# Order of the GpSimd stages within a self-attention slot: y-low row duplication and probability scaling

A Trainium2 kernel in raw Bass, reviewed for correctness before it was run.

## The reference

~~~python
import numpy as np
import jax
import jax.numpy as jnp
def _softmax(x, axis=-1):
    return jax.nn.softmax(x, axis=axis)
def _gelu(x):
    return jax.nn.gelu(x, approximate=True)
def _silu(x):
    return jax.nn.silu(x)
def _sigmoid(x):
    return jax.nn.sigmoid(x)
def _layernorm(x, axis=-1, eps=1e-05):
    m = jnp.mean(x, axis=axis, keepdims=True)
    v = jnp.var(x, axis=axis, keepdims=True)
    return (x - m) / jnp.sqrt(v + eps)
def _scatter_add(tgt, idx, src, axis=0):
    return tgt.at[idx].add(src)
def _segment_sum(src, seg, n):
    return jax.ops.segment_sum(src, seg, n)
kernel_name = 'mk_decoder_postln_d1_seqx_r4_22a964'
def setup_inputs(seed: int=0):
    np.random.seed(seed)
    _w = jnp.asarray
    def _rec_inputs():
        import jax
        import jax.numpy as jnp
        _rk = jax.random.key(seed)
        x = 7.22e-05 + 1 * jax.random.normal(jax.random.fold_in(_rk, 1), (32, 256, 256), jnp.float32)
        _lenS = 256 - jax.random.randint(jax.random.fold_in(_rk, 7), (32,), 0, max(1, 256 // 4) + 1, jnp.int32)
        _lenS2 = 120 - jax.random.randint(jax.random.fold_in(_rk, 8), (32,), 0, max(1, 120 // 4) + 1, jnp.int32)
        _ctx_1024P = jax.random.normal(jax.random.fold_in(_rk, 11), (32, 16, 256), jnp.float32)
        _ctx_1024c = jax.random.dirichlet(jax.random.fold_in(_rk, 511), 0.3 * jnp.ones((16,), jnp.float32), (32, 120))
        _ctx_1024t = jnp.einsum('bsk,bkd->bsd', _ctx_1024c, _ctx_1024P)
        _ctx_1024t = _ctx_1024t * jax.lax.rsqrt(jnp.mean(jnp.square(_ctx_1024t)) + 1e-12) * 0.953939
        ctx_1024 = 4.13588e-05 + 0.999923 * (_ctx_1024t + 0.3 * jax.random.normal(jax.random.fold_in(_rk, 611), (32, 120, 256), jnp.float32))
        return (x, ctx_1024)
    x, ctx_1024 = _rec_inputs()
    def _L0_attn_setup():
        import jax, jax.numpy as jnp
        import numpy as np
        B, T, C = (2, 512, 256)
        H, L = (16, 72)
        D_HEAD = C // H
        key = jax.random.key(seed)
        ks = jax.random.split(key, 7)
        s = 0.02
        return {'x': jax.random.normal(ks[0], (B, T, C), dtype=jnp.float32), 'latent_w': jax.random.normal(ks[1], (C, L), dtype=jnp.float32) * s, 'latent_b': jax.random.normal(ks[2], (L,), dtype=jnp.float32) * s, 'Wd_w': jax.random.normal(ks[3], (H, C, L), dtype=jnp.float32) * s, 'Wd_b': jax.random.normal(ks[4], (H, L), dtype=jnp.float32) * s, 'out_w': jax.random.normal(ks[5], (H * L, C), dtype=jnp.float32) * s, 'out_b': jax.random.normal(ks[6], (C,), dtype=jnp.float32) * s}
    _L0_attn_all = _L0_attn_setup()
    _L0_attn_in = {k: v for k, v in _L0_attn_all.items() if k in ('latent_w', 'latent_b', 'Wd_w', 'Wd_b', 'out_w', 'out_b')}
    del _L0_attn_all
    def _L0_xattn_setup():
        import jax, jax.numpy as jnp
        import numpy as np
        key = jax.random.key(seed)
        ks = jax.random.split(key, 7)
        B, S, D, H, Dh = (4, 512, 256, 16, 64)
        return {'query_input': jax.random.normal(ks[0], (B, S, D), jnp.float32), 'key_input': jax.random.normal(ks[1], (B, S, D), jnp.float32), 'value_input': jax.random.normal(ks[2], (B, S, D), jnp.float32), 'Wq': jax.random.normal(ks[3], (D, H, Dh), jnp.float32) * 0.03, 'Wk': jax.random.normal(ks[4], (D, H, Dh), jnp.float32) * 0.03, 'Wv': jax.random.normal(ks[5], (D, H, Dh), jnp.float32) * 0.03, 'Wo': jax.random.normal(ks[6], (H, Dh, D), jnp.float32) * 0.03}
    _L0_xattn_all = _L0_xattn_setup()
    _L0_xattn_in = {k: v for k, v in _L0_xattn_all.items() if k in ('Wq', 'Wk', 'Wv', 'Wo')}
    del _L0_xattn_all
    def _L0_ffn_setup():
        import jax, jax.numpy as jnp
        import numpy as np
        B, S, D = (4, 1024, 256)
        E, F_EXP = (16, 512)
        F_C = 2.0
        F_SH = 512
        key = jax.random.key(seed)
        ks = jax.random.split(key, 8)
        s = 0.02
        return {'hidden_states': jax.random.normal(ks[0], (B, S, D), jnp.float32), 'gate_w': jax.random.normal(ks[1], (E, D), jnp.float32) * s, 'Wg': jax.random.normal(ks[2], (E, F_EXP, D), jnp.float32) * s, 'Wu': jax.random.normal(ks[3], (E, F_EXP, D), jnp.float32) * s, 'Wd': jax.random.normal(ks[4], (E, D, F_EXP), jnp.float32) * s, 'Ws_g': jax.random.normal(ks[5], (F_SH, D), jnp.float32) * s, 'Ws_u': jax.random.normal(ks[6], (F_SH, D), jnp.float32) * s, 'Ws_d': jax.random.normal(ks[7], (D, F_SH), jnp.float32) * s}
    _L0_ffn_all = _L0_ffn_setup()
    _L0_ffn_in = {k: v for k, v in _L0_ffn_all.items() if k in ('gate_w', 'Wg', 'Wu', 'Wd', 'Ws_g', 'Ws_u', 'Ws_d')}
    del _L0_ffn_all
    return {'x': x, 'ctx_1024': ctx_1024, 'L0_attn_latent_w': _L0_attn_in['latent_w'], 'L0_attn_latent_b': _L0_attn_in['latent_b'], 'L0_attn_Wd_w': _L0_attn_in['Wd_w'], 'L0_attn_Wd_b': _L0_attn_in['Wd_b'], 'L0_attn_out_w': _L0_attn_in['out_w'], 'L0_attn_out_b': _L0_attn_in['out_b'], 'L0_xattn_Wq': _L0_xattn_in['Wq'], 'L0_xattn_Wk': _L0_xattn_in['Wk'], 'L0_xattn_Wv': _L0_xattn_in['Wv'], 'L0_xattn_Wo': _L0_xattn_in['Wo'], 'L0_ffn_gate_w': _L0_ffn_in['gate_w'], 'L0_ffn_Wg': _L0_ffn_in['Wg'], 'L0_ffn_Wu': _L0_ffn_in['Wu'], 'L0_ffn_Wd': _L0_ffn_in['Wd'], 'L0_ffn_Ws_g': _L0_ffn_in['Ws_g'], 'L0_ffn_Ws_u': _L0_ffn_in['Ws_u'], 'L0_ffn_Ws_d': _L0_ffn_in['Ws_d']}
def reference(x, ctx_1024, L0_attn_latent_w, L0_attn_latent_b, L0_attn_Wd_w, L0_attn_Wd_b, L0_attn_out_w, L0_attn_out_b, L0_xattn_Wq, L0_xattn_Wk, L0_xattn_Wv, L0_xattn_Wo, L0_ffn_gate_w, L0_ffn_Wg, L0_ffn_Wu, L0_ffn_Wd, L0_ffn_Ws_g, L0_ffn_Ws_u, L0_ffn_Ws_d):
    import jax
    import jax.numpy as jnp
    def _L0_attn_ref(x, latent_w, latent_b, Wd_w, Wd_b, out_w, out_b):
        import jax, jax.numpy as jnp
        import numpy as np
        B, T, C = (2, 512, 256)
        H, L = (16, 72)
        D_HEAD = C // H
        b, t, c = x.shape
        h = Wd_w.shape[0]
        d_head = c // h
        Wdkv = x @ latent_w + latent_b
        q = jnp.einsum('btc,hcl->bhtl', x, Wd_w) + Wd_b[None, :, None, :]
        scores = jnp.einsum('bhtl,bsl->bhts', q, Wdkv) / jnp.asarray(np.sqrt(d_head), dtype=x.dtype)
        causal = jnp.tril(jnp.ones((t, t), dtype=bool))
        scores = jnp.where(causal[None, None, :, :], scores, -jnp.inf)
        attn = jax.nn.softmax(scores, axis=-1)
        y = jnp.einsum('bhts,bsl->bhtl', attn, Wdkv)
        z = jnp.transpose(y, (0, 2, 1, 3)).reshape(b, t, h * Wdkv.shape[-1])
        return z @ out_w + out_b
    def _L0_xattn_ref(query_input, key_input, value_input, Wq, Wk, Wv, Wo):
        import jax, jax.numpy as jnp
        import numpy as np
        q = jnp.einsum('bsd,dhk->bshk', query_input, Wq)
        k = jnp.einsum('bsd,dhk->bshk', key_input, Wk)
        v = jnp.einsum('bsd,dhk->bshk', value_input, Wv)
        depth = Wq.shape[-1]
        q = q * depth ** (-0.5)
        logits = jnp.einsum('bthk,bfhk->bhft', k, q)
        weights = jax.nn.softmax(logits, axis=-1)
        ctx = jnp.einsum('bhft,bthk->bfhk', weights, v)
        return jnp.einsum('bfhk,hkd->bfd', ctx, Wo)
    def _L0_ffn_ref(hidden_states, gate_w, Wg, Wu, Wd, Ws_g, Ws_u, Ws_d):
        import jax, jax.numpy as jnp
        import numpy as np
        B, S, D = (4, 1024, 256)
        E, F_EXP = (16, 512)
        F_C = 2.0
        F_SH = 512
        b, s, d = hidden_states.shape
        e = gate_w.shape[0]
        cap = int(s * F_C / e)
        logits = jnp.einsum('bsd,ed->bse', hidden_states, gate_w)
        scores = jax.nn.softmax(logits, axis=-1).transpose(0, 2, 1)
        topk_w, topk_idx = jax.lax.top_k(scores, cap)
        x_tok = jnp.take_along_axis(hidden_states[:, None, :, :], topk_idx[..., None], axis=2)
        g = jnp.einsum('becd,efd->becf', x_tok, Wg)
        u = jnp.einsum('becd,efd->becf', x_tok, Wu)
        h = jax.nn.gelu(g, approximate=False) * u
        eo = jnp.einsum('becf,edf->becd', h, Wd) * topk_w[..., None]
        offs = (jnp.arange(b) * s)[:, None, None]
        flat_idx = (topk_idx + offs).reshape(-1)
        flat = jnp.zeros((b * s, d), hidden_states.dtype)
        flat = flat.at[flat_idx].add(eo.reshape(-1, d))
        out = flat.reshape(b, s, d)
        gs = jnp.einsum('bsd,fd->bsf', hidden_states, Ws_g)
        us = jnp.einsum('bsd,fd->bsf', hidden_states, Ws_u)
        shared = jnp.einsum('bsf,df->bsd', jax.nn.gelu(gs, approximate=False) * us, Ws_d)
        return out + shared
    x = _layernorm(x + _L0_attn_ref(x, L0_attn_latent_w, L0_attn_latent_b, L0_attn_Wd_w, L0_attn_Wd_b, L0_attn_out_w, L0_attn_out_b), axis=-1)
    x = _layernorm(x + _L0_xattn_ref(x, ctx_1024, ctx_1024, L0_xattn_Wq, L0_xattn_Wk, L0_xattn_Wv, L0_xattn_Wo), axis=-1)
    x = _layernorm(x + _L0_ffn_ref(x, L0_ffn_gate_w, L0_ffn_Wg, L0_ffn_Wu, L0_ffn_Wd, L0_ffn_Ws_g, L0_ffn_Ws_u, L0_ffn_Ws_d), axis=-1)
    return x
_drawn_inputs = setup_inputs
def setup_inputs(seed=0):
    import zlib
    import numpy as np
    out = dict(_drawn_inputs(seed))
    spreads = {}
    factors = {'L0_attn_latent_b': 4.507,
     'L0_attn_Wd_w': 6.584,
     'L0_attn_Wd_b': 22.455,
     'L0_attn_out_b': 2.781,
     'L0_xattn_Wq': 2.877,
     'L0_xattn_Wk': 2.884,
     'L0_ffn_gate_w': 8.0,
     'L0_ffn_Wg': 8.0,
     'L0_ffn_Wu': 8.0,
     'L0_ffn_Wd': 8.0,
     'L0_ffn_Ws_g': 8.0,
     'L0_ffn_Ws_u': 8.0,
     'L0_ffn_Ws_d': 8.0}
    for name, (base, spread) in spreads.items():
        noise = np.random.default_rng([zlib.crc32(name.encode()), seed]).standard_normal(out[name].shape)
        drawn = base * np.exp(spread * noise) if base else spread * noise
        out[name] = jnp.asarray(drawn.astype(out[name].dtype))
    for name, factor in factors.items():
        out[name] = (out[name] * factor).astype(out[name].dtype)
    return out
~~~

## The kernel before

This version passed the check below.

Parts that the change does not touch are left out, as marked.

~~~python
from collections import namedtuple
from contextlib import ExitStack
import numpy as np
import concourse.bass as bass
from concourse import mybir
F32 = mybir.dt.float32
F32R = mybir.dt.float32r
U32 = mybir.dt.uint32
ALU = mybir.AluOpType
ACT = mybir.ActivationFunctionType
AXIS = mybir.AxisListType
P = 128
B, T, C = 32, 256, 256
H, L = 16, 72
S, DH = 120, 64
E, F = 16, 512
CAP = int(T * 2.0 / E)
KC = C // P
TT = T // P
NP = H // 2
SEQS = 4
BODY = SEQS * NP
BODIES = B // SEQS
RING = 4
FT = F // P
GB = P // E
NG = B // GB
REST = 2 * L - P
AT = 96
GATHERS = B * CAP // P
N_W = 2 * KC * F + F // P * C
WD_PARTS = 4
EPS = 1e-5
MASKED = -3e38
SELF_SCALE = float(C // H) ** -0.5
CROSS_SCALE = float(DH) ** -0.5
# ... lines 37 to 53 left out
def upto_two(J, b, per=1, more=0):
    return J * (2 * per) + (per * (b + 1) + more)
def at_most(count, most):
    return min(count, most) if isinstance(count, int) else count
def step_exists(J, g):
# ... lines 59 to 75 left out
def two(pe, out, stat_hi, stat_lo, mov_hi, mov_lo, start, stop):
    pe.matmul(out, stat_hi, mov_hi, start=start, stop=False, skip_group_check=True)
    rows = slice(0, AT + REST)
    return pe.matmul(out, stat_lo[rows], mov_lo[rows], start=False, stop=stop, skip_group_check=True)
Engines = namedtuple("Engines", "sync gpsimd tensor scalar vector")
class Alloc:
# ... lines 82 to 85 left out
    def sb(self, name, shape, dt=F32):
        return self.ctx.enter_context(self.nc.sbuf_tensor(f"{self.tag}_{name}", shape, dt))
    def split(self, name, shape):
        return self.sb(name + "_hi", shape, F32R), self.sb(name + "_lo", shape, F32R)
    def sem(self, name):
        self.sems.append(self.nc.alloc_semaphore(name=f"{self.tag}_{name}"))
# ... lines 92 to 97 left out
QT = H * L // P
DIRECT = 6
OW_RING = 3
SA_BODY = 32
QUAD = 4
Y_RING = 6
GAP = AT - L
SA_BODIES = B * NP // SA_BODY
SA_GROUPS = SA_BODY // (2 * NP)
GROUP = 2 * NP
GROUPS = B // 2
def upto_slot(J, g, per=1, more=0):
    return J * (SA_BODY * per) + (per * (g + 1) + more)
def upto_group(J, c, per=1, more=0):
# ... lines 112 to 116 left out
def upto_quad(J, g, per=1):
    return J * (SA_BODY // (2 * QUAD) * per) + per * (g // (2 * QUAD) + 1)
def packed(g):
    return g // QUAD % 2 == 1
def y_at(J, g):
    return (SA_BODY * J + g) % Y_RING
def slot_exists(J, g):
    return not isinstance(J, int) or 0 <= SA_BODY * J + g < B * NP
def group_exists(J, c):
# ... lines 126 to 134 left out
def moves(piece):
    _, first, end, _ = piece
    return 1 + (end > REST) + (first < REST)
TILE_MOVES = [sum(moves(piece) for piece in pieces(j)) for j in range(QT)]
def moved(J, t):
# ... lines 140 to 142 left out
CROSS = ("wv", "wk", "wq", "wo")
W_COLS = 512
W_PIECES = KC * H * DH // W_COLS
class CrossAhead:
    def __init__(self, al, first):
# ... lines 148 to 153 left out
        with ExitStack() as lent:
            self.w = {n: tuple(lent.enter_context(al.nc.sbuf_tensor(f"cross_{n}_{part}", self.shapes[n], F32R)) for part in ("hi", "lo"))
# ... lines 156 to 163 left out
def self_attention(nc, al, bank, ident, cross, d):
# ... lines 165 to 180 left out
    with ExitStack() as first:
        first.enter_context(nc.sbuf_tensor("sa_between", [P, (RING + 4) * 2 * 3 * P - 2 * KC * DIRECT * P], F32))
        wh_hi, wh_lo = (first.enter_context(nc.sbuf_tensor(f"sa_wh_{n}", [P, KC, DIRECT * P], F32R)) for n in ("hi", "lo"))
        wd_raw = first.enter_context(nc.sbuf_tensor("sa_wd_raw", [P, KC, H * L], F32))
        lw_raw = first.enter_context(nc.sbuf_tensor("sa_lw_raw", [P, KC, P], F32))
        wh_raw = first.enter_context(nc.sbuf_tensor("sa_wh_raw", [P, KC, DIRECT * P], F32))
        used = KC * (H * L + P + DIRECT * P)
        first.enter_context(nc.sbuf_tensor("sa_below", [P, 2 * (RING + Y_RING) * T - used], F32))
        ow_raw = first.enter_context(nc.sbuf_tensor("sa_ow_raw", [P, OW_RING, 2, 2 * C], F32))
    prob = al.sb("prob", [P, RING, 2, 3 * P])
    pT_hi, pT_lo = al.split("pT", [P, 2, 2, 3 * P])
    y_hi, y_lo = al.sb("y_hi", [P, RING, 2, T], F32R), al.sb("y_lo", [P, Y_RING, 2, T], F32R)
    res = al.sb("res", [P, 2, TT, C])
    x1 = al.sb("x1", [P, 2, TT, C])
# ... lines 195 to 198 left out
    Q, SC, TR, PV, O = bank[0], bank[1:3], bank[3:5], bank[5], bank[6:8]
    HEAD = Q, O[1], *TR, O[0], PV
# ... lines 201 to 221 left out
    kv_tr, kvhi_done, kv_done = al.sem("kv_tr"), al.sem("kvhi_done"), al.sem("kv_done")
    ydup_done = al.sem("ydup_done")
    y_in = al.sem("y_in")
    q_mm, qhi_done, qlo_done = al.sem("q_mm"), al.sem("qhi_done"), al.sem("qlo_done")
    s_mm, s_read, exp_done = al.sem("s_mm"), al.sem("s_read"), al.sem("exp_done")
    inv_done, p_done = al.sem("inv_done"), al.sem("p_done")
    p_tr, pThi_done, pTlo_done = al.sem("p_tr"), al.sem("pThi_done"), al.sem("pTlo_done")
    pv_mm, yhi_done, ylo_done = al.sem("pv_mm"), al.sem("yhi_done"), al.sem("ylo_done")
    st_done, mv_done, ve_done, rstd_done, x1_done = (
        al.sem("st_done"), al.sem("mv_done"), al.sem("ve_done"), al.sem("rstd_done"), al.sem("x1_done"))
    spare_dve, spare_pool, spare_sp = cross.spare["dve"], cross.spare["pool"], cross.spare["sp"]
    def wd_part(n):
        return slice(n * H * L // WD_PARTS, (n + 1) * H * L // WD_PARTS)
    def wh_part(n):
        return slice(n * 2 * P, (n + 1) * 2 * P)
    KV_MM, KV_TR = 0, 1
    Q_SLOT, Q_SLOT_FIRST = (2, 3, 5, 6, 8, 9, 11, 12, 14), (None, None, None, 6, 8, 10, 12, 13, 14)
    HEAD_SLOT = (1, 2, 7)
    SPLITS = ("lw", None), ("wh", 0), ("wh", 1), ("wd", 1), ("wh", 2), ("wd", 2), ("wd", 3), ("wd", 0)
    SPLIT_SLOT = {2: 0, 3: 2, 4: 3, 5: 6, 6: 8, 7: 9}
    SPLIT_LO_SLOT = {2: 0, 3: 2, 4: 3, 5: 7, 6: 9, 7: 10}
    SPLIT_BEFORE = {3: 4, 4: 6, 5: 6, 6: 7, 7: 7, 8: 7, QT: 8}
    X_NEXT, X_SPLIT = 3, (8, 11)
    WARM, CONST = 9, 11
    SL, IL, TL, PL, OL = 6, 7, 8, 10, 12
    LAST = GROUP - 2
    RES_IN, RES = (GROUP + 4, GROUP + 5), (GROUP + 6, GROUP + 9)
    X1_LATE, READ_LAST = 2 * GROUP + 7, 2 * GROUP - 2
    READ, STATS, RSTD, X1 = (LAST + OL + 1, LAST + OL + 2), (GROUP + 14, 2 * GROUP + 2), (GROUP + 15, 2 * GROUP + 3), (2 * GROUP + 2, 2 * GROUP + 5)
    STAGE_FROM, STAGE_STEP = 40, 6
    sthi_done, stlo_done = Later(owhi_done, NP), Later(ow_done, 2 * NP)
    WV_IN, WK_IN, WQ_HI_IN, WQ_LO_IN, WO_IN = 0, 1, 2, 4, 6
    OW_LOAD, OW_HI = {3: 6, 4: 13, 5: 15, 6: 17, 7: 19}, (4, 10, 12, 14, 16, 18, 20, 22)
# ... lines 255 to 271 left out
    def sync(sp):
# ... lines 273 to 330 left out
        def slot(J, m):
# ... lines 332 to 350 left out
            if t is not None and group_exists(J, c):
                j = t % QT
                need_alone(sp, qlo_done, upto_tile(J, t), spare_sp)
                need(sp, s_mm, upto_slot(J, c * GROUP + 2 * (pieces(j)[-1][0] // 2 - RING) + 1, 2))
                for h, lo, end, row in pieces(j):
                    if skipped(J, t, h):
# ... lines 357 to 359 left out
                    sp.dma_start(f32(q[lo:end, r, hh]), f32(q_tile[row:row + n, t % 2])).then_inc(landed, 16)
                    if end > REST:
                        at = max(lo, REST)
                        sp.dma_start(f32(q[L + at - REST:L + end - REST, r, hh, 0]),
                                     f32(q_tile[row + at - lo:row + n, t % 2, 0])).then_inc(landed, 16)
                    if lo < REST:
                        to = min(end, REST)
                        sp.dma_start(f32(q[AT + lo:AT + to, r, hh, 1]), f32(q_tile[row:row + to - lo, t % 2, 0])).then_inc(landed, 16)
            g = m - PL
            if slot_exists(J, g) and packed(g) and g % QUAD == 1:
                y, n, r = y_at(J, g - 1), y_at(J, g + 1), (g - 1) % RING
                need_alone(sp, ylo_done, upto_slot(J, g), spare_sp)
                need(sp, o_mm, upto_slot(J, g - 2))
                for to, rows, frm in ((y_lo[L:AT, y:y + 2, 1], slice(0, GAP), y_lo), (y_lo[L:AT, n:n + 2, 0], slice(GAP, 2 * GAP), y_lo),
                                      (y_lo[P - REST:P, n:n + 2, 0], slice(0, REST), y_hi), (y_lo[L:AT, n:n + 2, 1], slice(2 * GAP, L), y_lo)):
                    at = r if frm is y_hi else y
                    sp.dma_start(f32(to), f32(frm[rows, at:at + 2, 0])).then_inc(y_in, 16)
            if u == X_NEXT and group_exists(J, c + 1):
                need(sp, xlo_done, upto_row(J, c, 1))
                load_xT(J, c + 1)
                if first_body(J) and c == 0:
                    sp.dma_start(obias[:], d["obias"]).then_inc(x1_obias_in, 16)
            if first_body(J):
                for p, at in OW_LOAD.items():
                    if m == at:
                        sp.wait_ge(ow_done, 2 * (p - OW_RING + 1))
                        load_ow(p)
            for c, i in due(J, m, RES_IN):
                need(sp, o_read, upto_row(J, c, i - 2))
                if isinstance(J, int) and J * SA_GROUPS + c == 0:
                    sp.wait_ge(ow_done, 2 * (2 * OW_RING))
                sp.dma_start(x_res[:, i], d["x"][J * (2 * SA_GROUPS) + (2 * c + i)].rearrange("(t p) c -> p t c", p=P)).then_inc(res_in[i], 16)
            for c, i in due(J, m, x1_at(J, m)):
                need(sp, x1_done, upto_row(J, c, i, TT))
                sp.dma_start(d["x1"][J * (2 * SA_GROUPS) + (2 * c + i)].rearrange("(t p) c -> p t c", p=P), x1[:, i]).then_inc(x1_out[i], 16)
        return slot
    def gpsimd(pool):
        pool.memset(f32(kvT_b[:, 0]), 0.0).then_inc(const, 1)
        pool.memset(ident[:], 0.0).then_inc(const, 1)
        pool.memset(mask[:], 0.0).then_inc(const, 1)
        pool.memset(half[:], -0.5).then_inc(const, 1)
        pool.memset(minus_low[:], -1.0).then_inc(const, 1)
        pool.memset(f32(kvT_b[:, 1]), 0.0).then_inc(const, 1)
        pool.wait_ge(const, 6)
        pool.affine_select(out=ident[:], in_=ident[:], compare_op=ALU.not_equal, fill=1.0, base=0,
                           pattern=[[-1, P]], channel_multiplier=1).then_inc(const, 1)
        pool.affine_select(out=minus_low[:], in_=minus_low[:], compare_op=ALU.is_ge, fill=0.0, base=-L,
                           pattern=[[-GAP, 2]], channel_multiplier=1).then_inc(const, 1)
        pool.affine_select(out=mask[:, 0], in_=mask[:, 0], compare_op=ALU.is_ge, fill=MASKED, base=0,
                           pattern=[[-1, P]], channel_multiplier=1).then_inc(const, 1)
        pool.affine_select(out=mask[:, 2], in_=mask[:, 2], compare_op=ALU.is_ge, fill=MASKED, base=0,
                           pattern=[[-1, P]], channel_multiplier=1).then_inc(const, 1)
        pool.wait_ge(const, CONST - 1)
        pool.memset(f32(q[64:96, :, :, 1]), 0.0).then_inc(const, 1)
        pool.wait_ge(const, CONST)
        def split_x(J, c, i):
            need(pool, xhi_done, upto_row(J, c, i))
            pool.tensor_tensor(x_lo[:, c % 2, :, i], xT_raw[:, :, i], f32(x_hi[:, c % 2, :, i]), ALU.subtract).then_inc(xlo_done, 1)
        def slot(J, m):
            for h, r, hh in heads_at(J, m):
                pool.wait_ge(head_hi, h + 1)
                pool.tensor_scalar(q[AT:AT + REST, r, hh, 1], f32(q[0:REST, r, hh, 0]), 1.0, 1.0, ALU.mult, ALU.mult).then_inc(head_dup, 1)
                pool.wait_ge(head_dup, h + 1)
            g = m - IL
            if slot_exists(J, g):
                r = g % RING
                need_alone(pool, inv_done, upto_slot(J, g), spare_pool)
                for hh in range(2):
                    pool.tensor_scalar(prob[:, r, hh, 0:P], prob[:, r, hh, 0:P], inverse[:, r, 2 * hh:2 * hh + 1],
                                       1.0, ALU.mult, ALU.mult)
                    pool.tensor_scalar(prob[:, r, hh, P:3 * P], prob[:, r, hh, P:3 * P],
                                       inverse[:, r, 2 * hh + 1:2 * hh + 2], 1.0, ALU.mult, ALU.mult).then_inc(p_done, 1)
            g = m - PL
            if slot_exists(J, g):
                r = g % RING
                need(pool, p_done, at_most(upto_slot(J, m - IL, 2), 2 * B * NP))
                need_alone(pool, yhi_done, upto_slot(J, g), spare_pool)
                own = slice(int(packed(g) and g % QUAD < 2), 2)
                pool.tensor_scalar(y_lo[AT:AT + REST, y_at(J, g), own], f32(y_hi[0:REST, r, own]), 1.0, 1.0, ALU.mult, ALU.mult).then_inc(ydup_done, 1)
                need(pool, ydup_done, upto_slot(J, g))
            c, u = m // GROUP, m % GROUP
            if u == KV_MM and group_exists(J, c):
                need(pool, p_done, upto_slot(J, m - IL, 2))
                need_alone(pool, kvTa_done, upto_group(J, c), spare_pool)
                pool.tensor_scalar(kvT_b[0:L, c], f32(kvT_a[0:L, c]), 1.0, 1.0, ALU.mult, ALU.mult).then_inc(kvTb_done, 1)
                need(pool, kvTb_done, upto_group(J, c, 2, -1))
                pool.tensor_tensor(kvT_b[AT:AT + REST, c], kvT[0:REST], f32(kvT_b[0:REST, c]), ALU.subtract).then_inc(kvTb_done, 1)
                need(pool, kvTb_done, upto_group(J, c, 2))
            if u in X_SPLIT and group_exists(J, c + 1):
                split_x(J, c + 1, X_SPLIT.index(u))
            for c, i in due(J, m, x1_at(J, m)):
                need(pool, x1_out[i], upto_group(J, c - 1, 16))
                need_alone(pool, rstd_done, upto_row(J, c, i), spare_pool)
                for t in range(TT):
                    pool.tensor_scalar(x1[:, i, t], res[:, i, t], meanvar[:, i, t, 0:1], rstd[:, i, t:t + 1],
                                       ALU.subtract, ALU.mult).then_inc(x1_done, 1)
                if x1_at(J, m)[i] == X1_LATE:
                    pool.wait_ge(x1_done, upto_row(J, c, i, TT))
            for c, i in due(J, m, RES):
                if isinstance(J, int) and J * SA_GROUPS + c == 0 and i == 0:
                    pool.wait_ge(x1_obias_in, 32)
                need(pool, res_in[i], upto_group(J, c, 16))
                for t in range(TT):
                    pool.tensor_tensor(x_res[:, i, t], x_res[:, i, t], obias[:], ALU.add).then_inc(xres_done, 1)
                need(pool, xres_done, upto_row(J, c, i, TT))
            for c, i in due(J, m, later(J, m, RSTD)):
                need(pool, ve_done, upto_row(J, c, i))
                pool.tensor_tensor(rstd[:, i], var_eps[:, i], half[:], ALU.pow).then_inc(rstd_done, 1)
        return slot
    def tensor(pe):
        pe.sem_inc(q_mm, DIRECT // 2)
        pe.wait_ge(const, 1)
        for _ in range(WARM):
            pe.matmul(TR[0][:], kvT_b[:, 0, 0, 0:P], kvT_b[:, 0].rearrange("p i t -> p (i t)"), start=True, stop=True, skip_group_check=True)
        def first_latents():
            for i in range(2):
                out = kv_bank(0, 0)[:, i * T:i * T + T]
                pe.wait_ge(w_hi, 1)
                pe.wait_ge(xhi_done, i + 1)
                for k in range(KC):
                    pe.matmul(out, lw_hi[:, k], x_hi[:, 0, k, i], start=k == 0, stop=False, skip_group_check=True)
                pe.wait_ge(w_lo, 1)
                for k in range(KC):
                    pe.matmul(out, lw_lo[:, k], x_hi[:, 0, k, i], start=False, stop=False, skip_group_check=True)
                pe.wait_ge(xlo_done, i + 1)
# ... lines 485 to 505 left out
        def slot(J, m):
            g = m - SL
            if slot_exists(J, g):
                c, p, i = g // GROUP, g % GROUP // 2, g % 2
                r, k = p % RING, c % 2
# ... lines 511 to 519 left out
                for hh in range(2):
                    need(pe, s_read, upto_slot(J, g - 1, 4, 2 * hh - 2))
                    for t in range(TT):
                        tk, keys = slice(t * P, t * P + P), slice(0, (t + 1) * P)
# ... lines 524 to 542 left out
            if t is not None and group_exists(J, c):
# ... lines 544 to 555 left out
                mm.then_inc(q_mm, 1)
            g = m - PL
            if slot_exists(J, g):
                r, k, i = g % 2, g // GROUP % 2, g % 2
                if g % GROUP == 0:
                    need(pe, kv_done, upto_group(J, g // GROUP))
                need(pe, pTlo_done, upto_slot(J, g, 2))
                need(pe, ylo_done, upto_slot(J, g - 1))
                out = PV[:].rearrange("l (h t) -> l h t", h=2)
                three(pe, out, kv_hi[:, k, i, 0], kv_lo[:, k, i, 0], pT_hi[:, r, :, 0:T], pT_lo[:, r, :, 0:T], True, False)
                three(pe, out[:, :, P:T], kv_hi[:, k, i, 1], kv_lo[:, k, i, 1], pT_hi[:, r, :, T:3 * P],
                      pT_lo[:, r, :, T:3 * P], False, True).then_inc(pv_mm, 1)
            g = m - TL
            if slot_exists(J, g):
                r = g % RING
                for hh in range(2):
                    need(pe, p_done, upto_slot(J, g, 2, hh - 1))
                    need(pe, pTlo_done, upto_slot(J, g - 1, 2, hh - 1))
                    for n in range(3):
                        mm = pe.transpose(TR[hh][:, n * P:n * P + P], prob[:, r, hh, n * P:n * P + P], ident[:])
# ... lines 576 to 578 left out
            g = m - OL
            if slot_exists(J, g):
                r, c, p, i = g % RING, g // GROUP, g % GROUP // 2, g % 2
                need(pe, ylo_done, upto_slot(J, g))
                need(pe, ydup_done, upto_slot(J, g))
                if first_body(J) and c == 0 and i == 0:
                    pe.wait_ge(ow_done, 2 * (p + 1))
                if p == 0:
                    need(pe, o_read, upto_row(J, c, i - 2))
                y = y_at(J, g)
                parts = [(y_hi, r, 0, 0), (y_hi, r, 0, 1)]
                if not packed(g):
                    parts += [(y_lo, y, 1, 0), (y_lo, y, 1, 1)]
                elif p % 2 == 1:
                    parts += [(y_lo, y_at(J, g - 2), 1, -1), (y_lo, y, 1, 0), (y_lo, y, 1, 1)]
                for part, n, a, hh in parts:
                    if a == 1 and hh < 0:
                        need(pe, y_in, upto_quad(J, g, 64))
                    w = slice((2 * p + hh) * C, (2 * p + hh + 1) * C)
                    rows = slice(0, AT + REST if a == 1 and (hh != 0 or not packed(g)) else P)
                    for t in range(TT):
                        tk = slice(t * P, t * P + P)
# ... lines 601 to 605 left out
    def scalar(act):
# ... lines 607 to 632 left out
        def kv_rows(J, c):
            need(act, kv_tr, upto_group(J, c))
            need(act, pv_mm, upto_slot(J, (c - 1) * GROUP - 1))
            act.activation(kv_hi[:, c].rearrange("p i t l -> p (i t l)"), kv_bank(J, c)[:], ACT.Copy).then_inc(kvhi_done, 1)
        def slot(J, m):
            c, u = m // GROUP, m % GROUP
            if u == KV_MM and group_exists(J, c):
# ... lines 640 to 643 left out
                act.activation(kvT[:].rearrange("p i t -> p (i t)"), kv_bank(J, c)[:], ACT.Identity, bias=lbias[:, 0:1]).then_inc(kvT_done, 1)
                need(act, s_mm, upto_slot(J, (c - 1) * GROUP - 1, 2))
                act.activation(kvT_a[:, c].rearrange("p i t -> p (i t)"), kv_bank(J, c)[:], ACT.Identity, bias=lbias[:, 0:1]).then_inc(kvT_done, 1)
            if u == KV_TR and group_exists(J, c) and not (first_body(J) and c == 0):
# ... lines 648 to 653 left out
            if t is not None and group_exists(J, c):
# ... lines 655 to 657 left out
                act.activation(q_tile[:, t % 2, 0].rearrange("p i t -> p (i t)"), Q[:], ACT.Identity,
                               bias=qbias[:, j:j + 1]).then_inc(qhi_done, 1)
            g = m - PL
            if slot_exists(J, g):
                r = g % RING
                need(act, pv_mm, upto_slot(J, g))
                if first_body(J) and g == 0:
                    act.wait_ge(w_lo, len(SPLITS))
                need(act, o_mm, upto_slot(J, g - RING))
                if g % QUAD < 2 and packed(g - QUAD):
                    need(act, y_in, upto_quad(J, g - QUAD, 64))
                act.activation(y_hi[:, r].rearrange("l h t -> l (h t)"), PV[:], ACT.Copy).then_inc(yhi_done, 1)
            g = m - TL
            if slot_exists(J, g):
                r = g % 2
                for hh in range(2):
                    need(act, p_tr, upto_slot(J, g, 2, hh - 1))
                    if hh == 0:
                        need(act, pv_mm, upto_slot(J, g - 2))
                    act.activation(pT_hi[:, r, hh], TR[hh][:, 0:3 * P], ACT.Copy).then_inc(pThi_done, 1)
            if u == KV_TR and group_exists(J, c) and first_body(J) and c == 0:
                kv_rows(J, c)
            g = m - SL
            if slot_exists(J, g):
                r = g % RING
                for hh in range(2):
                    for t in range(TT):
                        n = 2 * hh + t
                        need(act, s_read, upto_slot(J, g, 4, n - 3))
                        cols = slice(0, P) if t == 0 else slice(P, 3 * P)
                        act.activation(prob[:, r, hh, cols], prob[:, r, hh, cols], ACT.Exp, bias=shift[:, r, n:n + 1],
# ... lines 689 to 703 left out
    def vector(dve):
# ... lines 705 to 710 left out
        def split_ow(p):
            part, raw = ow_pair(p)
            dve.wait_ge(owhi_done, p + 1)
            for a in range(2):
                cols = slice(C if a == 1 and p % 4 == 2 else 0, 2 * C)
                dve.scalar_tensor_tensor(out=part[:, a, cols], in0=f32(part[:, a, cols]), scalar=minus_low[:, a:a + 1], in1=raw[:, a, cols],
                                         op0=ALU.mult, op1=ALU.add).then_inc(ow_done, 1)
        def split_first_x(i):
            dve.wait_ge(xhi_done, i + 1)
# ... lines 720 to 730 left out
        def slot(J, m):
            c, u = m // GROUP, m % GROUP
            g = m - SL
            if slot_exists(J, g):
                r = g % RING
                need(dve, p_tr, upto_slot(J, g - RING, 2))
                for hh in range(2):
                    need_alone(dve, s_mm, upto_slot(J, g, 2, hh - 1), spare_dve)
                    for t in range(TT):
                        n = 2 * hh + t
# ... lines 741 to 745 left out
            if first_body(J):
                for k, at in SPLIT_LO_SLOT.items():
                    if m == at and SPLIT_SLOT[k] < at:
                        split_weight(k)
            g = m - IL
            if slot_exists(J, g):
                r = g % RING
                need(dve, exp_done, upto_slot(J, g, 4))
                dve.reciprocal(inverse[:, r], total[:, r]).then_inc(inv_done, 1)
            for h, r, hh in heads_at(J, m):
# ... lines 756 to 769 left out
            if u == KV_MM and group_exists(J, c):
                need(dve, kvT_done, upto_group(J, c, 2))
                dve.scalar_tensor_tensor(out=kvT_a[:, c], in0=f32(kvT_a[:, c]), scalar=minus_low[:, 0:1], in1=kvT[:],
                                         op0=ALU.mult, op1=ALU.add).then_inc(kvTa_done, 1)
            g = m - PL
            if slot_exists(J, g):
                r = g % RING
                need(dve, yhi_done, upto_slot(J, g))
                low = slice(0, L if packed(g) else AT)
                dve.tensor_tensor(y_lo[low, y_at(J, g)].rearrange("l h t -> l (h t)"), PV[low, :],
                                  f32(y_hi[low, r].rearrange("l h t -> l (h t)")), ALU.subtract).then_inc(ylo_done, 1)
            g = m - TL
            if slot_exists(J, g):
                r = g % 2
                for hh in range(2):
                    need(dve, pThi_done, upto_slot(J, g, 2, hh - 1))
                    dve.tensor_tensor(pT_lo[:, r, hh], TR[hh][:, 0:3 * P], f32(pT_hi[:, r, hh]),
                                      ALU.subtract).then_inc(pTlo_done, 1)
# ... lines 788 to 790 left out
            for c, i in due(J, m, (READ_LAST, READ_LAST + 1) if last and m < GROUP else READ):
                need(dve, o_mm, upto_slot(J, c * GROUP + LAST + i))
                need(dve, xres_done, upto_row(J, c, i, TT))
                dve.tensor_tensor(res[:, i].rearrange("p t c -> p (t c)"), O[i][:, 0:TT * C],
# ... lines 795 to 810 left out
            for k, n, j in staged(J, m, 1):
                need(dve, sthi_done, k + 1)
                dve.scalar_tensor_tensor(out=cross.st_lo[:], in0=cross.st_raw[:, k % 2], scalar=scale_of(n),
                                         in1=f32(cross.st_hi[:]), op0=ALU.mult, op1=ALU.subtract).then_inc(stlo_done.own, 1)
        return slot
    done = {"const": Later(const, CONST), "xT_in": Later(xT_in, 32 * GROUPS), "res_in": [Later(res_in[i], 16 * GROUPS) for i in range(2)],
            "kvT_mm": Later(kvT_mm, GROUPS), "kv_tr": Later(kv_tr, GROUPS), "q_mm": Later(q_mm, QT * GROUPS), "s_mm": Later(s_mm, 2 * B * NP),
            "p_tr": Later(p_tr, 2 * B * NP), "pv_mm": Later(pv_mm, B * NP), "xhi_done": Later(xhi_done, B), "kvhi_done": Later(kvhi_done, GROUPS),
            "qhi_done": Later(qhi_done, QT * GROUPS), "yhi_done": Later(yhi_done, B * NP), "kvTa_done": Later(kvTa_done, GROUPS),
            "kv_done": Later(kv_done, GROUPS), "qlo_done": Later(qlo_done, QT * GROUPS), "ylo_done": Later(ylo_done, B * NP),
            "inv_done": Later(inv_done, B * NP), "st_done": Later(st_done, B * TT), "mv_done": Later(mv_done, B * TT),
            "ve_done": Later(ve_done, B), "rstd_done": Later(rstd_done, B), "xres_done": Later(xres_done, B * TT), "x1_done": Later(x1_done, B * TT)}
    return Engines(sync, gpsimd, tensor, scalar, vector), done
def cross_attention(nc, al, bank, ident, weight_of, token_of, first, cross, d):
# ... lines 825 to 856 left out
    XT, M, QK, SC, TR, CX, O = *bank[0:3], bank[3:5], *bank[5:8]
# ... lines 858 to 867 left out
    SCORES_T, VALUE_T, INDEX_T = XT[0:SEQS * E, 0:T], XT[0:CAP, SEQS * E:2 * SEQS * E], XT[0:CAP, 0:SEQS * E]
    GATE_T, LOGITS = M[0:2 * E, 0:T], M[:, T:T + TT * 2 * E]
# ... lines 870 to 877 left out
    s_mm, max_done, exp_done = al.sem("s_mm"), al.sem("max_done"), al.sem("exp_done")
    inv_done, p_done = al.sem("inv_done"), al.sem("p_done")
    p_tr, pThi_done, pTlo_done = al.sem("p_tr"), al.sem("pThi_done"), al.sem("pTlo_done")
    cx_mm, cxhi_done, cxlo_done = al.sem("cx_mm"), al.sem("cxhi_done"), al.sem("cxlo_done")
# ... lines 882 to 887 left out
    iv_tr, first_done = al.sem("iv_tr"), al.sem("first_done")
    spare_dve, spare_pool, spare_act, spare_pe, spare_sp = (first.spare[n] for n in ("dve", "pool", "act", "pe", "sp"))
    QL, SL, IL, TL, CL, OL = 2, 4, 5, 6, 8, 10
    NORM, X2T, GATE = 18, 20, 21
    SOFT = (SEQS - 1) * NP + GATE + 1
    SCORES, ROUNDS = SOFT + NP, CAP // 8
    COLS = SCORES + 2 * NP + 8
    ROUND_AT = (SCORES + 1, SCORES + NP - 1, SCORES + NP, SCORES + NP + 1)
    BESIDE, GATE_SPLIT, V1_LATE = (1, 3, 5), 7, 4
    W0_HI, W0_LO, X0_IN, W1_IN, W1_HI, W1_LO, X1_IN, W1_DOWN = (4, 5, 10), (4, 5, 13), (0, 1, 4, 4), 2, (7, 8, 9), 12, 5, 13
    HI_COUNT = {(0, 0): 1, (0, 1): 2, (1, 0): 3, (1, 1): 4, (1, 2): 5, (0, 2): 6}
    WEIGHTS = WG, WU, WD
# ... lines 900 to 941 left out
    def gpsimd(pool):
# ... lines 943 to 959 left out
        def slot(J, m):
            if isinstance(J, int) and J == 0 and m == 0:
                first_values()
            g = m - IL
            if step_exists(J, g):
                r = g % RING
                need_alone(pool, inv_done, upto(J, g), spare_pool)
                for t in range(TT):
                    for hh in range(2):
                        n = 2 * t + hh
                        ins = pool.tensor_scalar(prob[:, r, t, hh], prob[:, r, t, hh], inverse[:, r, n:n + 1], 1.0,
                                                 ALU.mult, ALU.mult)
                ins.then_inc(p_done, 1)
            if m % NP == NORM % NP and seq_exists(J, (m - NORM) // NP):
                need(pool, ve_done, upto_seq(J, (m - NORM) // NP))
# ... lines 975 to 993 left out
    def tensor(pe):
# ... lines 995 to 997 left out
        def slot(J, m):
# ... lines 999 to 1002 left out
            if u is not None:
                need(pe, x2Tlo_done, at_most(upto_seq(J, (m - X2T) // NP), B))
                need_alone(pe, score_done, J + (u + 1), spare_pe)
                for t in range(TT):
# ... lines 1007 to 1009 left out
            if u is not None:
                need(pe, x2Tlo_done, at_most(upto_seq(J, (m - X2T) // NP), B))
                need(pe, xTlo_done, at_most(upto_seq(J, m // NP), B))
                need_alone(pe, as_float, J + (u + 1), spare_pe)
                pe.transpose(VALUE_T, value[:], ident[0:SEQS * E, 0:SEQS * E])
# ... lines 1015 to 1054 left out
            if step_exists(J, g):
# ... lines 1056 to 1059 left out
                Q, K = qk_bank(J, g)[:, 0:T], qk_bank(J, g)[:, T:T + 2 * S]
# ... lines 1061 to 1088 left out
            if step_exists(J, g):
                r = g % RING
                need(pe, p_done, upto(J, g))
                need(pe, pTlo_done, upto(J, g - 1))
                for hh in range(2):
# ... lines 1094 to 1096 left out
            if m % NP == X2T % NP and seq_exists(J, (m - X2T) // NP):
                b = (m - X2T) // NP
                need(pe, x2_done, upto_seq(J, b))
                need(pe, xTlo_done, at_most(upto_seq(J, b + 2), B))
                for k in range(KC):
                    for t in range(TT):
                        mm = pe.transpose(XT[:, k * T + t * P:k * T + t * P + P], x2[:, b % 2, t, k * P:k * P + P], ident[:])
                mm.then_inc(x2_tr, 1)
            if m % NP == GATE % NP and seq_exists(J, (m - GATE) // NP):
                b = (m - GATE) // NP
                need(pe, x2Tlo_done, upto_seq(J, b))
                need(pe, vlo_done, at_most(upto_seq(J, b + 2, 2), 2 * B))
                for k in range(KC):
                    both = gate[:, k].rearrange("p h e -> p (h e)")
# ... lines 1111 to 1375 left out
CHUNK = 512
CHUNKS = B * CAP // CHUNK
XBODY = 2 * CHUNKS
XBODIES = E // 2
TILES = CHUNK // P
WG, WU, WD = slice(0, KC * F), slice(KC * F, 2 * KC * F), slice(2 * KC * F, 2 * KC * F + FT * C)
LAST, ROWS, DOWN, EVICT = FT, FT + 1, FT + 2, FT + 3
PARTS_OF_CHUNK = range(EVICT + 1)
DOWN_END = EVICT + 1
GATE_PRODUCTS, UP_PRODUCTS = DOWN_END + 1, DOWN_END + 1 + FT
THEN = {31: ((2, 0),), 46: ((1, EVICT), (2, 1), (2, 2), (2, 3), (2, LAST), (2, DOWN), (2, ROWS), (2, DOWN_END), (2, EVICT)),
        47: ((3, 0), (3, 1), (3, ROWS), (3, 2), (3, 3), (3, LAST), (3, DOWN), (3, EVICT))}
PE_AT = {6: ((0, ROWS),), 11: ((1, GATE_PRODUCTS), (1, UP_PRODUCTS), (1, ROWS)), 12: ((1, GATE_PRODUCTS + 1),), 13: ((1, UP_PRODUCTS + 1),),
         14: ((1, GATE_PRODUCTS + 2), (1, UP_PRODUCTS + 2)), 15: ((1, GATE_PRODUCTS + 3),), 22: ((1, UP_PRODUCTS + 3), (1, DOWN), (1, DOWN_END)), **THEN}
ACT_AT = {6: ((0, ROWS),), 11: ((1, 0), (1, ROWS)), 13: ((1, 1),), 15: ((1, 2),), 22: ((1, 3), (1, LAST)), **THEN}
DVE_AT = {7: ((0, ROWS),), 11: ((1, ROWS),), 12: ((1, 0),), 14: ((1, 1),), 15: ((1, 2),), 23: ((1, 3), (1, LAST)), 46: ((2, 0), *THEN[46]), 47: THEN[47]}
POOL_AT = SP_AT = {6: ((0, ROWS),), 11: ((1, ROWS),), 15: ((1, 0),), **THEN}
EXPERTS_AHEAD = {(0, ROWS), (1, ROWS), (1, DOWN), (1, DOWN_END), *((1, f) for f in range(FT + 1)), *(at for parts in THEN.values() for at in parts)}
CROSS_FROM = 9
# ... lines 1395 to 1423 left out
class FirstExpert:
    def __init__(self, al):
        with ExitStack() as lent:
            self.raw = lent.enter_context(al.nc.sbuf_tensor("first_w_raw", [P, N_W], F32))
            self.hi, self.lo = (lent.enter_context(al.nc.sbuf_tensor(f"first_w_{n}", [P, N_W], F32R)) for n in ("hi", "lo"))
            self.x_raw = lent.enter_context(al.nc.sbuf_tensor("first_x_raw", [P, 2, TILES, C], F32))
            self.next_raw = lent.enter_context(al.nc.sbuf_tensor("next_w_raw", [P, N_W], F32))
            lent.enter_context(al.nc.sbuf_tensor("first_between", [P, 2 * N_W], F32))
            self.next_hi, self.next_lo = (lent.enter_context(al.nc.sbuf_tensor(f"next_w_{n}", [P, N_W], F32R)) for n in ("hi", "lo"))
# ... lines 1433 to 1455 left out
def experts(al, bank, ident, weight_of, token_of, ahead, first, done, d):
# ... lines 1457 to 1473 left out
    DB, GB, UB = bank[2:4], bank[4:6], bank[6:8]
# ... lines 1475 to 1491 left out
    SGL, SDL, SNL = 0, 1, 2
    FP = FT // 2
    ALL = E * CHUNKS
# ... lines 1495 to 1520 left out
    GL, DL = 1, 2
    PARTS = slice(0, 2 * KC * F), slice(2 * KC * F, N_W)
# ... lines 1523 to 1855 left out
    def vector(dve):
# ... lines 1857 to 1860 left out
        def part(J, m, f):
# ... lines 1862 to 1866 left out
            if exists(J, n):
                i = n % 2
                if f < FT:
# ... lines 1870 to 1872 left out
                    need(dve, hlo_done, n_of(J, n, FT, f - FT - 1))
                    dve.tensor_tensor(hid[:, f % 2], act_g[:, f % 2], UB[f % 2][:], ALU.mult).then_inc(hid_done, 1)
                if 0 < f <= FT:
                    need(dve, hhi_done, n_of(J, n, FT, f - FT))
# ... lines 1877 to 1909 left out
        def shared_up(J, b):
# ... lines 1911 to 1915 left out
            for fp in range(FP):
# ... lines 1917 to 1919 left out
                need(dve, shlo_done, upto_two(J, b - 1, FP, fp - FP + 1))
                dve.tensor_tensor(hid[:, fp], act_g[:, fp], UB[fp][:], ALU.mult).then_inc(shid_done.own, 1)
            for fp in range(FP):
                need(dve, shhi_done, upto_two(J, b, FP, fp - FP + 1))
# ... lines 1924 to 1974 left out
def program(nc, d):
    with ExitStack() as ctx:
        al = Alloc(nc, ctx, "all")
        bank = [ctx.enter_context(nc.psum_tensor(f"bank{i}", [P, 512], F32)) for i in range(8)]
# ... lines 1979 to 2017 left out
def kernel(**inputs):
# ... lines 2019 to 2057 left out
    for name, v in laid.items():
        arrays[f"in_{name}"] = np.ascontiguousarray(v)
        d[name] = nc.dram_tensor(f"in_{name}", v.shape, F32, kind="ExternalInput").ap()
    for name, shape, dt in (("x1", (B, T, C), F32), ("x2", (B, T, C), F32), ("acc", (B, T, C), F32),
                            ("x2T", (B, P, 2 * KC * T), F32), ("cw", (len(CROSS), 2, P, KC * H * DH), F32)):
        d[name] = nc.dram_tensor(f"mid_{name}", shape, dt, kind="Internal").ap()
    d["out"] = nc.dram_tensor("out", (B, T, C), F32, kind="ExternalOutput").ap()
# ... lines 2065 to 2067 left out
~~~

## The change

In each self-attention slot, GpSimd both scales the probabilities of the pair seven slots back and copies 16 high rows of the attention output into the low tile of the pair ten slots back. The change issues the copy first, so it no longer queues behind four wide multiplications. The wait on GpSimd's own earlier scaling is moved back one slot, because the current slot's scaling now comes after the copy. Tiles, operands and semaphores stay the same.

~~~diff
--- before.py
+++ after.py
@@ -419,8 +419,16 @@
             for h, r, hh in heads_at(J, m):
                 pool.wait_ge(head_hi, h + 1)
                 pool.tensor_scalar(q[AT:AT + REST, r, hh, 1], f32(q[0:REST, r, hh, 0]), 1.0, 1.0, ALU.mult, ALU.mult).then_inc(head_dup, 1)
                 pool.wait_ge(head_dup, h + 1)
+            g = m - PL
+            if slot_exists(J, g):
+                r = g % RING
+                need(pool, p_done, at_most(upto_slot(J, m - 1 - IL, 2), 2 * B * NP))
+                need_alone(pool, yhi_done, upto_slot(J, g), spare_pool)
+                own = slice(int(packed(g) and g % QUAD < 2), 2)
+                pool.tensor_scalar(y_lo[AT:AT + REST, y_at(J, g), own], f32(y_hi[0:REST, r, own]), 1.0, 1.0, ALU.mult, ALU.mult).then_inc(ydup_done, 1)
+                need(pool, ydup_done, upto_slot(J, g))
             g = m - IL
             if slot_exists(J, g):
                 r = g % RING
                 need_alone(pool, inv_done, upto_slot(J, g), spare_pool)
@@ -428,16 +436,8 @@
                     pool.tensor_scalar(prob[:, r, hh, 0:P], prob[:, r, hh, 0:P], inverse[:, r, 2 * hh:2 * hh + 1],
                                        1.0, ALU.mult, ALU.mult)
                     pool.tensor_scalar(prob[:, r, hh, P:3 * P], prob[:, r, hh, P:3 * P],
                                        inverse[:, r, 2 * hh + 1:2 * hh + 2], 1.0, ALU.mult, ALU.mult).then_inc(p_done, 1)
-            g = m - PL
-            if slot_exists(J, g):
-                r = g % RING
-                need(pool, p_done, at_most(upto_slot(J, m - IL, 2), 2 * B * NP))
-                need_alone(pool, yhi_done, upto_slot(J, g), spare_pool)
-                own = slice(int(packed(g) and g % QUAD < 2), 2)
-                pool.tensor_scalar(y_lo[AT:AT + REST, y_at(J, g), own], f32(y_hi[0:REST, r, own]), 1.0, 1.0, ALU.mult, ALU.mult).then_inc(ydup_done, 1)
-                need(pool, ydup_done, upto_slot(J, g))
             c, u = m // GROUP, m % GROUP
             if u == KV_MM and group_exists(J, c):
                 need(pool, p_done, upto_slot(J, m - IL, 2))
                 need_alone(pool, kvTa_done, upto_group(J, c), spare_pool)
~~~

## The check

The check is the build for the chip, then a run in the instruction-level simulator with its race detector on. The run must end, and the outputs must be finite and agree with the reference within bounds. The ways it can end:

A. it passes
B. a data race: two accesses to the same memory (SBUF, PSUM or DRAM) that nothing orders, a PSUM bank conflict among them
C. a semaphore race: a wait that different increments can meet, or an increment or clear that is not ordered with a wait and can change what the wait sees
D. deadlock or hang: instructions wait on each other for ever, whether the build finds the cycle, the simulator stops, or the run times out
E. NaN or inf turns up in an output or on the way
F. wrong values: finite, but they differ from the reference by more than the check allows
G. a read of memory that was never written or still holds another tile's data, or an access out of bounds
H. the build refuses the kernel: no space, an operand or instruction that the hardware rules do not allow, or a check of the builder such as low-precision accumulation
I. the chip stops the program with an error

## The review, before the run

**Self-wait counts (highest risk).** The moved block waits on a semaphore that GpSimd itself increments, so an unadjusted count would hang. It now asks for `upto_slot(J, m - 1 - IL, 2)`.
- J=0, m=10: the wait is for 2·(2+1)=6. Slots 7, 8 and 9 have issued pairs 0, 1 and 2, which is 6 increments.
- Looped J, m=0: the wait is for 64J−14. The previous body's m=31 scaled g=24, giving 64(J−1)+50 = 64J−14. These match.
- Last body (J=8), m=7: the wait is for 64·8+0=512, which is the total. At m=8 and 9 `at_most` caps it at 512.
- The `KV_MM` block still waits for `m - IL`. It stays after the scaling, so its count is already issued.

**Deadlock across engines.** The only new edge is that scaling of m−7 follows `yhi_done` of m−10.
- ACT produces that in slot m after `pv_mm` of m−10. PE issues it in its PL stage from `pTlo_done` of m−10 and `ylo_done` of m−11, which DVE produced in slots m−2 and m−1.
- PE's visible `p_done` wait is in TL for g=m−8, which GpSimd issued in slot m−1. The delayed p_done(m−7) is first needed in PE slot m+1.
- DVE's SL stage needs `p_tr` up to m−10, done in PE slot m−2. DVE's IL stage needs exp of m−7, done in ACT slot m−1.
- ACT also waits for `o_mm` of m−14 (PE slot m−2) and for `y_in` of an earlier quad. At g=0 it waits for `w_lo`, whose last late split is DVE slot 10, ahead of DVE's PL stage.
- None of these wait for the current slot's scaling, so no cycle appears. The x split, x1, residual and rstd work already followed the copy, so its position relative to the copy is unchanged.

**`y_lo` rows 96:112.** The slot is reused after `Y_RING` = 6 pairs. Its last PE reader is pair g−6, or g−4 when packed. ACT waits for `o_mm` up to g−RING = g−4 before raising `yhi_done`, and the copy still waits for that. DVE writes rows below 96; SP writes 72:96 and 112:128. These are disjoint.

**`y_hi[0:REST, r]`.** ACT rewrites it for g+4 after `o_mm` of g. PE issues that only after `need(pe, ydup_done, upto_slot(J, g))`. Safe.

**`prob` and `inverse`.** Scaling still waits for `inv_done` of its pair. DVE's ring reuse waits for `p_tr`, which follows `p_done`. The copy touches neither tensor, so losing its implied `inv_done` costs nothing.

**Implied orderings through GpSimd.** `ydup_done(g)` used to imply p_done(g+3) and now implies p_done(g+2). PE waits for `p_done` itself, earlier in the same slot and for a later pair. In the other direction, `p_done` now implies one more copy, which is stronger.

The earlier self-wait no longer covers an x split, x1 or rstd operation issued late in slot m−1. Those share no bytes with the copy, and the retained `need(pool, ydup_done, ...)` covers them before scaling starts. x1 at slot 37 and the next residual add at slot 38 still have that wait between them. The Trainium skill's GPSIMD Engine Reference says consecutive Pool instructions do not order the cores against each other. Here no Pool instruction reads or overwrites what an unwaited Pool instruction wrote.

**Startup overlay.** The raw weights lie under `y_hi` and part of `y_lo`. ACT's `w_lo` wait at g=0 guards them, and the copy inherits it through `yhi_done`.

**Semaphores.** GpSimd alone increments `p_done` and `ydup_done`, and their totals are unchanged.

**Operands, PSUM, numerics.** The instructions are identical, none touches PSUM, and the arithmetic is the same.

**Least trusted place.** The omitted PE and SP lines deserve the least trust. A hidden wait for the current slot's `p_done` ahead of PE's PL stage would close a cycle. A hidden late load guarded by `ydup_done` would lose one slot of cover. The visible structure suggests neither.

Chances: A 0.93, B 0.02, C 0.01, D 0.025, E 0.002, F 0.006, G 0.003, H 0.003, I 0.001.

Forecast: A.

## The result

The version failed with a data race.

~~~text
RaceCondition: Serialization hazard (Pool instruction with Q7 core 6 writing SBUF partitions 96-111 then Pool instruction with Q7 core 0 writing SBUF partitions 96-111): the earlier instruction is Pool instruction #48 and engine Pool is only synchronized with Pool instructions through #47 when the current instruction issues; two Q7 cores both reading, or both writing, the same 16 SBUF partitions at the same time can corrupt data and hang the Pool engine (seen on trn2 hardware). Make the Pool engine wait for the earlier instruction's completion before it issues the current one.
Earlier instruction:
I-2643 :  PL TensorTensor wait:S[sa_xhi_done]>=4 out=[dt.float32r@sa_xT_lo_set+1280:[[2048, 128], [512, 2], [1, 256]]] in=[dt.float32@sa_xT_raw_set+256:[[1024, 128], [512, 2], [1, 256]], dt.float32@sa_xT_hi_set+1280:[[2048, 128], [512, 2], [1, 256]]] op=AluOpType.subtract  update:S[sa_xlo_done]++1
Current instruction:
I-2647 :  PL TensorScalarPtr out=[dt.float32r@sa_y_lo_set+295936:[[3072, 16], [1, 512]]] in=[dt.float32@sa_y_hi_set+1024:[[2048, 16], [1, 512]], 1, 1] op0=AluOpType.mult reverse0=False op1=AluOpType.mult reverse1=False apply_transpose=False is_tensor_scalar_addr=False is_scalar_tensor_tensor=False is_tensor_tensor_scan=False negate_second_output=False  update:S[sa_ydup_done]++1
~~~

## The repair

A later version passed the same check. Against the failing version:

~~~diff
--- before.py
+++ after.py
@@ -441,36 +441,37 @@
             if u == KV_MM and group_exists(J, c):
                 need(pool, p_done, upto_slot(J, m - IL, 2))
                 need_alone(pool, kvTa_done, upto_group(J, c), spare_pool)
                 pool.tensor_scalar(kvT_b[0:L, c], f32(kvT_a[0:L, c]), 1.0, 1.0, ALU.mult, ALU.mult).then_inc(kvTb_done, 1)
                 need(pool, kvTb_done, upto_group(J, c, 2, -1))
                 pool.tensor_tensor(kvT_b[AT:AT + REST, c], kvT[0:REST], f32(kvT_b[0:REST, c]), ALU.subtract).then_inc(kvTb_done, 1)
                 need(pool, kvTb_done, upto_group(J, c, 2))
             if u in X_SPLIT and group_exists(J, c + 1):
                 split_x(J, c + 1, X_SPLIT.index(u))
+                need(pool, xlo_done, upto_row(J, c + 1, X_SPLIT.index(u)))
             for c, i in due(J, m, x1_at(J, m)):
                 need(pool, x1_out[i], upto_group(J, c - 1, 16))
                 need_alone(pool, rstd_done, upto_row(J, c, i), spare_pool)
                 for t in range(TT):
                     pool.tensor_scalar(x1[:, i, t], res[:, i, t], meanvar[:, i, t, 0:1], rstd[:, i, t:t + 1],
                                        ALU.subtract, ALU.mult).then_inc(x1_done, 1)
-                if x1_at(J, m)[i] == X1_LATE:
-                    pool.wait_ge(x1_done, upto_row(J, c, i, TT))
+                need(pool, x1_done, upto_row(J, c, i, TT))
             for c, i in due(J, m, RES):
                 if isinstance(J, int) and J * SA_GROUPS + c == 0 and i == 0:
                     pool.wait_ge(x1_obias_in, 32)
                 need(pool, res_in[i], upto_group(J, c, 16))
                 for t in range(TT):
                     pool.tensor_tensor(x_res[:, i, t], x_res[:, i, t], obias[:], ALU.add).then_inc(xres_done, 1)
                 need(pool, xres_done, upto_row(J, c, i, TT))
             for c, i in due(J, m, later(J, m, RSTD)):
                 need(pool, ve_done, upto_row(J, c, i))
                 pool.tensor_tensor(rstd[:, i], var_eps[:, i], half[:], ALU.pow).then_inc(rstd_done, 1)
+                need(pool, rstd_done, upto_row(J, c, i))
         return slot
     def tensor(pe):
         pe.sem_inc(q_mm, DIRECT // 2)
         pe.wait_ge(const, 1)
         for _ in range(WARM):
             pe.matmul(TR[0][:], kvT_b[:, 0, 0, 0:P], kvT_b[:, 0].rearrange("p i t -> p (i t)"), start=True, stop=True, skip_group_check=True)
         def first_latents():
             for i in range(2):
                 out = kv_bank(0, 0)[:, i * T:i * T + T]
~~~

## Which parts matter

Each of these was run through the same check:

- only the part of the repair at lines 450 to 450 (from `for c, i in due(J, m, x1_at(J, m)):`) of the failing version: failed with a data race, as before
- only the part of the repair at lines 456 to 457 (from `if x1_at(J, m)[i] == X1_LATE:`) of the failing version: failed with a data race, as before
- only the part of the repair at lines 468 to 468 (from `return slot`) of the failing version: failed with a data race, as before
- the repair without its part at lines 450 to 450 (from `for c, i in due(J, m, x1_at(J, m)):`) of the failing version: failed with a data race, as before
- the repair without its part at lines 456 to 457 (from `if x1_at(J, m)[i] == X1_LATE:`) of the failing version: failed with a data race, as before
- the repair without its part at lines 468 to 468 (from `return slot`) of the failing version: failed with a data race, as before

## Why

**What the old order provided.** The copy reads `y_hi[0:REST, r, own]`, which is partitions 0 to 15, and writes `y_lo[AT:AT + REST, ...]`, which is partitions 96 to 111. The tool names Q7 core 0 as the writer of partitions 96-111 for this instruction. An ordinary full-height GpSimd operation writes those same partitions with core 6. Nothing in GpSimd's program order keeps the two cores apart.

Before the change, the copy waited with `need(pool, p_done, at_most(upto_slot(J, m - IL, 2), 2 * B * NP))`. That is GpSimd waiting on a semaphore it raises itself, before an instruction that does not touch `prob`. In every slot that issues a scaling, the wait was for that scaling, issued just above the copy. There it therefore also covered everything GpSimd had issued at the end of the previous slot.

**What the change removes.** The copy now precedes the scaling and waits for `m - 1 - IL`. That scaling was issued in slot m-1, ahead of slot m-1's late work: `split_x`, the `x1` operations and the `rstd` power. Where one of these is last in its slot and has no wait of its own (an `x1` at `X1_LATE` has one), nothing shown makes GpSimd wait for its completion before the next slot's copy.

**The reported pair, counted out.**
- The earlier instruction writes `sa_xT_lo_set+1280`. With 2048 elements per partition that is 1024 + 256, so buffer 1 and row 1. It waits for `S[sa_xhi_done]>=4`, the fourth row. This is `split_x` for group 1, row 1, issued at J=0, u=11, m=11.
- The current instruction writes `sa_y_lo_set+295936` = 96·3072 + 1024, so `y_lo` slot 2. It reads `sa_y_hi_set+1024`, so `y_hi` slot 2. That fits g=2, hence m=12.
- At m=12 the copy waits for `p_done` ≥ `upto_slot(0, 4, 2)` = 10, which slot 11's scaling supplies. The split came after that scaling. This fits the message: the split is #48 and the engine is synchronised "through #47".
- The old wait was for `upto_slot(0, 5, 2)` = 12, which is slot 12's scaling, issued after the split.

The split at m=8 escapes at J=0. The first copy is at m=10, and its wait for 6 includes slot 9's scaling, issued after that split.

**The repair.** It gives each late operation its own completion wait:
- `need(pool, xlo_done, upto_row(J, c + 1, X_SPLIT.index(u)))` follows the split and removes the printed pair.
- `need(pool, x1_done, upto_row(J, c, i, TT))` replaces the wait made only when the offset is `X1_LATE`.
- `need(pool, rstd_done, upto_row(J, c, i))` follows the power.

The residual add already had such a wait on `xres_done`. The runs show that all three parts are required: each alone fails with a data race, and the repair without any one of them fails with a data race. No line of the repair is unrelated. It is a cure: GpSimd now waits for the earlier instruction's completion before issuing the copy, which is what the message asks for.

**Not settled.** The messages of the partial runs are not printed. That the remaining pairs are `x1` or `rstd` against a later copy is inferred from the code and from which parts were needed.

## On a chip

The tool message says that two Q7 cores both writing the same 16 SBUF partitions at once "can corrupt data and hang the Pool engine (seen on trn2 hardware)", so the hazard is a real one on the chip. The Trainium skill's GPSIMD Engine Reference supports the overlap itself, since a core starts the next Pool instruction when its own share is done, while others may still be finishing the last. No run here shows whether this pair would in fact collide on a chip.

## The review in hindsight

The review found the lost cover and then dismissed it: "The earlier self-wait no longer covers an x split, x1 or rstd operation issued late in slot m−1. Those share no bytes with the copy". It assumed that only shared bytes can conflict between two Pool instructions. It repeated that in "no Pool instruction reads or overwrites what an unwaited Pool instruction wrote".

The hazard is by core and 16-partition block. The copy moves data from partitions 0:16 to 96:112, while the x split covers all 128 partitions, so two different cores write 96:112.

The code gave the hint before any run. The copy does not use `prob`, yet GpSimd waited on its own `p_done` just before it. Cross-partition operations are followed by self-waits such as `need(pool, kvTb_done, ...)`, and `X1_LATE` has a self-wait on `x1_done`. For the moved wait the review checked that the new count could be reached; when it came to what the old wait had covered, it looked only for shared bytes.

"the retained `need(pool, ydup_done, ...)` covers them before scaling starts" is true but comes too late, because the unfenced instruction is the copy itself. The 0.02 for B was far too low, and the least-trusted place was put in omitted lines although the fault lay in shown ones.

## What to carry to other kernels

When an engine waits on its own semaphore before an instruction that does not use the data, ask what that wait fences. After any reordering, list every instruction issued since the point the new count covers. On GpSimd, an instruction that reads one 16-partition block and writes another needs every earlier Pool write to that destination block by another core to have completed, even when the tensors are different. Check the Pool instructions that follow it in the same way, and check reads too: the message names two cores both reading one block as well. Fence every late writer: here the repair used three separate waits, and leaving out any one of them still failed.
